# A change to a kernel

A Trainium2 kernel in raw Bass. Each change is traced through the code before it is run; then its result is given, and at the end why.

## The inputs

From the reference program:

~~~python
kernel_name = 'mk_recurrent_d2_jaxref_r8_3aef9d'
~~~

The reference program's inputs, by name, type and shape:

~~~text
L0_attn_hidden_states: float32 [8, 512, 128]
L0_attn_W_q: float32 [128, 128]
L0_attn_W_k: float32 [128, 128]
L0_attn_W_v: float32 [128, 128]
L0_attn_W_b: float32 [128, 4]
L0_attn_conv_w_q: float32 [128, 4]
L0_attn_conv_w_k: float32 [128, 4]
L0_attn_conv_w_v: float32 [128, 4]
L0_attn_fir_short_w: float32 [4, 32, 3]
L0_attn_fir_long_w: float32 [4, 32, 31]
L0_attn_W_fuse1: float32 [512, 256]
L0_attn_b_fuse1: float32 [256]
L0_attn_W_fuse2: float32 [256, 16]
L0_attn_b_fuse2: float32 [16]
L0_attn_others_log_tau: float32 [4]
L0_attn_norm_w: float32 [32]
L0_attn_W_o: float32 [128, 128]
L0_ffn_gate_w: float32 [128, 8]
L0_ffn_gate_b: float32 [8]
L0_ffn_w1: float32 [8, 128, 512]
L0_ffn_b1: float32 [8, 512]
L0_ffn_w2: float32 [8, 512, 128]
L0_ffn_b2: float32 [8, 128]
L0_ffn_ws1: float32 [128, 512]
L0_ffn_bs1: float32 [512]
L0_ffn_ws2: float32 [512, 128]
L0_ffn_bs2: float32 [128]
L1_attn_Wq: float32 [128, 128]
L1_attn_bq: float32 [128]
L1_attn_Wk: float32 [128, 128]
L1_attn_bk: float32 [128]
L1_ffn_bn_gamma: float32 [128]
L1_ffn_bn_beta: float32 [128]
L1_ffn_w_q: float32 [2048, 128]
L1_ffn_keys_p: float32 [8, 32, 2, 128]
L1_ffn_down: float32 [8192, 128]
L1_ffn_up: float32 [8192, 128]
~~~

## The kernel

This version passes the check below. Parts that the changes do not touch are left out, as marked.

~~~python
from contextlib import ExitStack
import numpy as np
import concourse.bass as bass
from concourse import mybir
F32 = mybir.dt.float32
U32 = mybir.dt.uint32
I32 = mybir.dt.int32
ALU = mybir.AluOpType
ACT = mybir.ActivationFunctionType
AX = mybir.AxisListType
NB, L, D = 8, 512, 128
TOK = NB * L
P = 128
TPB = L // P
NT = TOK // P
H, DK = 4, 32
C = 32
NCH = L // C
ITEMS = NB * NCH
PADV = 30
VW = PADV + L
E, HID = 8, 512
NX = E + 1
MB = HID // P
MT = 2
TT = MT * P
NTL = (2 * TOK + E * (TT - 1)) // TT
NTH = TOK // TT
# ... lines 29 to 34 stand in the diff
EB = NE // P
EPS = 1e-5
MIN_FLOOR, MAX_FLOOR = 0.01, 0.1
CREDIT = 2
def shape_constants():
# ... lines 40 to 42 left out
    parts = [
# ... lines 44 to 51 stand in the diff
        np.broadcast_to(np.tile(np.arange(NTH) * TT, E)[None, :], (P, E * NTH)),
        np.broadcast_to((np.arange(E)[None, :] < np.arange(E)[:, None]).reshape(1, E * E), (P, E * E)),
        np.broadcast_to(np.repeat(np.arange(NTL), E)[None, :], (P, NTL * E)),
# ... lines 55 to 61 stand in the diff
SMALLS, SMALL = {}, 0
for _n, _w in (("cw", 12), ("fs", 3), ("fl", 31), ("bf1", 2), ("nw", 1), ("b1", NX * MB), ("bq", 1), ("bk", 1),
# ... lines 64 to 66 left out
def gated_two_layer_kernel(nc, a, out):
    ctx = ExitStack()
    with ctx:
# ... lines 70 to 73 left out
        con = sb("con", [P, NCONST])
# ... lines 75 to 88 left out
        acc = sb("acc", [P, NT, D])
# ... lines 90 to 95 left out
        RA = sb("RA", [P, NT * D])
        RK = sb("RK", [P, ITEMS * 2 * C])
        RV = sb("RV", [P, NB * VW])
        RF = sb("RF", [P, 2 * TOK])
        RW = sb("RW", [P, 2 * NX * HID])
        RH = sb("RH", [P, 2 * MB * L])
        RP = sb("RP", [P, H * 16 * 16])
        RT = sb("RT", [P, 2 * L])
        RS = sb("RS", [P, 3 * NB * C])
        beta_it = sb("beta_it", [P, H, C])
        gl = sb("gl", [P, NT, E])
        banks = ctx.enter_context(nc.psum_tensor("bank", [P, 8 * 512], F32))
        pb = [banks[:, i * 512:(i + 1) * 512] for i in range(8)]
# ... lines 109 to 114 stand in the diff
        def col(name, n=None):
# ... lines 116 to 119 left out
        dT = RA[:, :].rearrange("p (b l) -> p b l", b=NB)
        kq = RK[:, :].rearrange("p (n s c) -> p n s c", s=2, c=C)
# ... lines 122 to 133 left out
        xg = RH[:, 2048:3072].rearrange("p (r q d) -> p r q d", r=EWN, q=MT)
        xgT = RH[:, 3072:3584].rearrange("p (r l) -> p r l", r=2)
        yE = RH[:, 3584:4096].rearrange("p (r q d) -> p r q d", r=2, q=MT)
        eb2 = eb2_t[:, :].rearrange("p (k d) -> p k d", k=EWN)
# ... lines 138 to 144 stand in the diff
        def S(name):
            if name not in s:
                s[name] = sem(name)
            return s[name]
        block = ctx.enter_context(nc.Block())
        x_d = a["x"].rearrange("(b q p) d -> b p q d", p=P, q=TPB)
        out_d = out.rearrange("(b q p) d -> b p q d", p=P, q=TPB)
# ... lines 152 to 158 stand in the diff
                b = pair * 2
# ... lines 160 to 183 left out
        kt = RT[:, :].rearrange("p (r n c) -> p r n c", r=2, n=NCH)
        cst = RA[:, 0:2 * NCH * 3 * C].rearrange("p (r n s c) -> p r n s c", r=2, n=NCH, s=3)
        blocks4 = blocks.rearrange("p (h c) -> p h c", h=H)
        vtok = vT[:, :, PADV:VW]
# ... lines 188 to 204 stand in the diff
        TH = TPB * H
        others = RH[:, 6 * L:6 * L + 3 * TH].rearrange("p (t h c) -> p t h c", h=H, c=3)
        osum, pval, pscale = (RH[:, 6 * L + k * TH:6 * L + (k + 1) * TH].rearrange("p (t h) -> p t h", h=H)
# ... lines 208 to 219 left out
        FIRS = [("s", 0), ("l", 0), ("s", 1), ("l", 1), ("s", 2)] + [("l", k) for k in range(2, 31)]
        FB = 13
# ... lines 222 to 230 stand in the diff
            body(NB, 0, False, True, True, False)
            body(NB + 1, 1, False, False, True, False)
        HP = 2
        diag = RA[:, :].rearrange("p (h x) -> p h x", h=H)[:, :, 0:C * C:C + 1]
        def substitute(eng, hs, done, prod_at, k0):
# ... lines 236 to 257 stand in the diff
            parts = len(loaded)
            for k in range(parts):
                dve.wait_ge(S(loaded[k]), 16)
                with dve.Fori(k * NB // parts, (k + 1) * NB // parts) as b:
# ... lines 262 to 676 left out
        def _(sp):
# ... lines 678 to 715 left out
            def tile_next(j):
                if j + EWN < NTL:
                    sp.wait_ge(S("ye_mm"), j + 1)
                    expert_of(j + EWN)
                    weights_in(j + EWN)
                if j + EWN < NTL:
                    sp.wait_ge(S("xt_mm"), j + 1)
                    sp.wait_ge(S(f"ld_xg{j % 2}"), 16 * ((j + 2) // 2 + 1))
                    rows_in(j + EWN)
                sp.wait_ge(S("ye_ready"), j + 1)
                sp.dma_start(ys_d[j * TT:(j + 1) * TT].rearrange("(q p) d -> p q d", p=P), yE[:, j % 2]).then_inc(S(f"ys_out{j % 2}"), 16)
            def chunk_out(b):
                r = b % 2
                sp.wait_ge(S("gram_v"), (b + 1) * TPB + TPB)
# ... lines 730 to 736 stand in the diff
                    sp.wait_ge(S("scattered"), 16 * 2 * NT)
                    for j in range(EWN):
# ... lines 739 to 742 left out
# ... lines 743 to 772 stand in the diff
                sp.dma_start(xr, x_d[bass.ds(b, 1)].squeeze(0)).then_inc(S("ld_xr"), 16)
            sync_layer1(sp)
        @block.gpsimd
        def _(pool):
# ... lines 777 to 779 left out
            pool.memset(RS[:, :], 0.0).then_inc(S("zeros"), 1)
# ... lines 781 to 789 left out
            for b in range(NB):
                for q in range(TPB):
                    pool.wait_ge(S("nrm_done"), b + 1 + CREDIT)
                    pool.wait_ge(S("gram_mm"), b * TPB + (q + 1))
                    pool.tensor_tensor(
                        KX[:, q % 2].rearrange("p n (h c) -> p n h c", h=H),
                        kq[:, b * NCH + q * 4:b * NCH + q * 4 + 4, 0, :].unsqueeze(2).to_broadcast([P, 4, H, C]),
                        blocks4.unsqueeze(1).to_broadcast([P, 4, H, C]), ALU.mult).then_inc(S("kx_ready"), 1)
# ... lines 798 to 817 stand in the diff
                    pool.wait_ge(S("mixed"), 4 * (n - 3))
# ... lines 819 to 826 stand in the diff
                    pool.wait_ge(S("ys_out0"), 16 * ((NTL + 1) // 2))
                    pool.wait_ge(S("ys_out1"), 16 * (NTL // 2))
# ... lines 829 to 836 stand in the diff
                pool.tensor_tensor(mC[:, 0], mC[:, 0], mC[:, 1], ALU.add).then_inc(S("fz_add"), 1)
# ... lines 838 to 851 stand in the diff
            pe.sem_inc(S("nrm_half"), 2 * CREDIT)
            pe.wait_ge(S("ld_const"), 80)
            for b0 in range(0, NB, 2):
                for r in range(2):
                    pe.wait_ge(S("xn_ready"), b0 + (r + 1))
                    pe.wait_ge(S("xT_ready"), b0 + (r + 1))
# ... lines 858 to 862 left out
            with pe.Fori(0, NB // 2) as pair:
                b0 = pair * 2
# ... lines 865 to 907 left out
            def body(b, r, conv_on, norm_on, products_on, experts_on):
# ... lines 909 to 940 left out
            pe.wait_ge(S("ha_ready"), NB * MB + 2)
            pe.wait_ge(S("ya_out"), NB + CREDIT)
            def rows_turn(j, bank):
# ... lines 944 to 951 stand in the diff
            def tile_hidden(j, b0):
                pe.wait_ge(S(f"ld_ew{j % EWN}"), 64 * (j // EWN + 1))
                pe.wait_ge(S("xt_ready"), j + 1)
                for m in range(MB):
                    if j >= 1:
                        ahead = 2 if j < NTB else 1
                        if j >= ahead:
                            pe.wait_ge(S("he_ready"), (j - ahead) * MB + 2 * (m // 2) + 2)
# ... lines 960 to 962 left out
            def tile_out(j, bank):
                pe.wait_ge(S("he_ready"), (j + 1) * MB)
                if j >= 1:
                    pe.wait_ge(S("ye_ready"), j)
                for q in range(MT):
                    y = bank[:, q * P:(q + 1) * P]
                    pe.matmul(y, ones[0:1, :], eb2[:, j % EWN, :], start=True, stop=False)
                    for m in range(MB):
                        mm = pe.matmul(y, hE[:, h_slot(j), m, q * P:(q + 1) * P], ew2[:, j % EWN, m, :],
                                       start=False, stop=(m == MB - 1))
                mm.then_inc(S("ye_mm"), 1)
            rows_turn(0, pb[6])
            for j in range(NTB):
                if j + 1 < NTB:
                    rows_turn(j + 1, pb[6])
                tile_hidden(j, 2 * (j % 2))
# ... lines 979 to 1026 stand in the diff
                    if k % 3 == 0:
                        rows_turn(j, pb[5])
# ... lines 1029 to 1048 stand in the diff
                    mm = pe.matmul(pb[m][:, :], wf1[:, k, m * P:(m + 1) * P], srcs[k], start=(k == 0), stop=(k == 3))
# ... lines 1050 to 1076 left out
            def body(b, r, gate, paths_on, out_on, _):
                if gate:
                    fuse_hidden(b, 0)
                if out_on:
                    mean_square(b - 2)
                if gate:
                    fuse_hidden(b, 1)
                if paths_on:
                    path_weights(b - 1, 1 - r)
                if gate:
# ... lines 1087 to 1093 stand in the diff
        def _(act):
            act.sem_inc(S("xT_ready"), CREDIT)
            act.sem_inc(S("beta_done"), CREDIT)
# ... lines 1097 to 1106 stand in the diff
            act.sem_inc(S("fz_rt"), 1)
# ... lines 1108 to 1110 left out
            with act.Fori(0, NB // 2) as pair:
                b0 = pair * 2
# ... lines 1113 to 1153 left out
            def nrm_root(b, r):
                act.wait_ge(S("nrm_done"), b + CREDIT)
                for k in range(2):
                    act.wait_ge(S("nrm_half"), 2 * b + (k + 1 + 2 * CREDIT))
                    op = act.activation(rn[:, k * L:(k + 1) * L], pb[(7, 2)[k]][:, :], ACT.Sqrt, bias=eps6)
                op.then_inc(S("nrm_rt"), 1)
            def kv_copy(b, r):
                act.wait_ge(S("k_turned"), b + 1)
                act.wait_ge(S("nrm_done"), b + 1 + CREDIT)
                act.sem_inc(S("mark"), 1)
# ... lines 1164 to 1174 stand in the diff
                if experts_on:
                    hidden(b)
                if isinstance(b, int) and b == 0:
                    act.wait_ge(S("topk"), 7)
                    act.activation(tw[:, 2, :], tw[:, 2, :], ACT.Exp).then_inc(S("top_e"), 1)
                if products_on:
                    kv_copy(b - 2, r)
                if norm_on:
                    nrm_root(b - 1, 1 - r)
                if experts_on:
                    shared_back(b, r)
# ... lines 1186 to 1192 stand in the diff
                if j >= 2:
# ... lines 1194 to 1200 stand in the diff
                for m in range(MB):
                    act.wait_ge(S("he_mm"), j * MB + 2 * (m // 2) + 2)
                    act.activation(hE[:, h_slot(j), m, :], pb[b0 + m // 2][:, (m % 2) * TT:(m % 2 + 1) * TT],
                                   ACT.Gelu, bias=eb1[:, j % EWN, m:m + 1]).then_inc(S("he_ready"), 1)
            def tile_back(j, bank):
                act.wait_ge(S("ye_mm"), j + 1)
                if j >= 2:
                    act.wait_ge(S(f"ys_out{j % 2}"), 16 * (j // 2))
                act.activation(yE[:, j % 2].rearrange("p q d -> p (q d)"), bank[:, 0:TT],
                               ACT.Copy).then_inc(S("ye_ready"), 1)
            act.wait_ge(S("ya_mm"), NB + 1)
            rows_back(0, pb[6])
            for j in range(NTB):
                if j + 1 < NTB:
                    rows_back(j + 1, pb[6])
                tile_hidden(j, 2 * (j % 2))
# ... lines 1217 to 1229 stand in the diff
                    if k % 3 == 0:
                        rows_back(j, pb[5])
# ... lines 1232 to 1257 stand in the diff
                if m == 0:
                    act.wait_ge(S("fl_mm"), b + 1)
                act.activation(hidT[:, r, m, :], pb[m][:, :], ACT.Gelu, bias=col("bf1", m)).then_inc(S("fh_ready"), 1)
            def exponentials(b):
                act.wait_ge(S("fg"), b * FG + 3)
                act.activation(others, others, ACT.Exp).then_inc(S("fg_e"), 1)
                act.activation(pval, lg[:, bass.ds(b * TPB, TPB), :, 3], ACT.Exp, scale=-1.0).then_inc(S("fg_e"), 1)
            def path_spread(b, r):
                act.wait_ge(S("pg_ready"), b + 1)
                act.wait_ge(S("fp_mm"), b + 1)
                act.activation(
                    Pst[:, r].rearrange("p q c (h d) -> p (q c h) d", h=H),
                    PG[:, bass.ds(b * TPB, TPB)].rearrange("p t c h -> p (t c h)").unsqueeze(2).to_broadcast([P, 64, DK]),
                    ACT.Copy).then_inc(S("fp_ready"), 1)
# ... lines 1272 to 1275 left out
            def root(b):
# ... lines 1277 to 1282 stand in the diff
                if out_on:
                    squares(b - 2, r)
                if gate:
                    fuse_gelu(b, r, 0)
                if out_on:
                    root(b - 2)
                if paths_on:
                    path_spread(b - 1, 1 - r)
# ... lines 1291 to 1299 stand in the diff
            dve.sem_inc(S("gl_done"), CREDIT)
            dve.sem_inc(S("conv_tap"), CONVC)
            dve.sem_inc(S("nrm_done"), CREDIT)
# ... lines 1303 to 1311 stand in the diff
# ... lines 1312 to 1315 left out
            dve.wait_ge(S("xn_turned"), CREDIT)
# ... lines 1317 to 1321 left out
            with dve.Fori(0, NB // 2) as pair:
                b0 = pair * 2
# ... lines 1324 to 1365 left out
            def taps(b, r):
                dve.wait_ge(S("conv_evac"), b + 1 + CREDIT)
                dve.wait_ge(S("silu_done"), b + 1)
                for k in range(4):
                    for c3 in range(3):
                        tap, src, dst = col("cw", c3 * 4 + k), pads[:, r, c3, k:k + L], cacc[:, r, c3, :]
# ... lines 1372 to 1377 left out
            def nrm_apply(b, r):
# ... lines 1379 to 1381 left out
# ... lines 1382 to 1391 stand in the diff
                    dve.wait_ge(S("gram_mm"), b * TPB + (q + 1 + CREDIT))
                    bank = pb[(3, 6, 5, 3)[q]][:, 0:8 * C].rearrange("p (n c) -> p n c", n=4)
                    dve.tensor_tensor(cst[:, r, q * 4:q * 4 + 4, 0:2, :].rearrange("p n s c -> p n (s c)"),
                                      bank[:, :, 0:2 * C], masks.unsqueeze(1).to_broadcast([P, 4, 2 * C]),
                                      ALU.mult).then_inc(S("gram_v"), 1)
            def route():
# ... lines 1398 to 1415 left out
                for k in range(5):
                    d = 1 << k
                    src, dst = run[1 - k % 2], run[k % 2]
# ... lines 1419 to 1452 left out
            def body(b, r, conv_on, norm_on, products_on, experts_on):
                if conv_on:
                    taps(b, r)
                if isinstance(b, int) and b == 0:
                    route()
                if products_on:
                    turn(b - 2, r)
                    mask_products(b - 2, r)
                if norm_on:
                    nrm_apply(b - 1, 1 - r)
# ... lines 1463 to 1473 left out
            def early_taps(b):
                at = {}
                for done in range(FA):
                    kind, k = FIRS[done]
                    final_tap = kind not in [x[0] for x in FIRS[done + 1:FA]]
                    part = pb[5 if kind == "s" else 7][:, :]
                    dst = (firs if kind == "s" else firl)[:, b, :] if final_tap else part
                    off = PADV - 2 + k if kind == "s" else k
                    src = vT[:, b, off:off + L]
# ... lines 1483 to 1490 left out
                    op.then_inc(S("fir"), 1)
# ... lines 1492 to 1496 left out
            substitute(dve, slice(HP, H), S("subst_v"), RT[:, 0:(H - HP) * 256], 0)
# ... lines 1498 to 1509 stand in the diff
                for j in range(first, first + count):
                    if j > 0:
                        dve.wait_ge(S("fir"), FA * NB + n * FB + j)
                    elif half:
                        dve.wait_ge(S("fir"), FA * NB + (n - NB + 1) * FB)
                    k = FIRS[FA + half * FB + j][1]
                    dve.scalar_tensor_tensor(dst, vT[:, b, k:k + L], col("fl", k), dst,
                                             ALU.mult, ALU.add).then_inc(S("fir"), 1)
            def mix(n):
                dve.wait_ge(S(f"y_back{n % 4}"), 64 * (n // 4 + 1))
                for k in range(2):
                    for q in range(2):
# ... lines 1522 to 1548 stand in the diff
                tiles = bass.ds(b * TPB, TPB)
                dve.wait_ge(S("fl_mm"), b + 1 + CREDIT)
# ... lines 1551 to 1608 left out
            def body(b, r, gate, paths_on, out_on, _):
                if paths_on:
                    gate_weights(b - 1)
                if out_on:
                    rms_norm(b - 2, r)
                if paths_on:
                    weigh(b - 1)
# ... lines 1616 to 1625 stand in the diff
# ... lines 1626 to 1654 left out
~~~

## The check

Each version is built for the chip and then run in the instruction-level simulator with its race detector on. The run must end, and the outputs must be finite and agree with the reference within bounds. A version can fail by a data race, a semaphore race, a deadlock, NaN or inf, wrong values, a read of memory that it has not written, or a refusal by the build. The simulator fills memory that was never written with NaN and refuses most reads of bytes that still belong to an earlier tile.

## Change 1, to the kernel above

~~~diff
--- before.py
+++ after.py
@@ -29,6 +29,7 @@
 EWN = 4
 SCAT0 = 24
 NTB = 23
+ONE_SLOT = NTB - 4
 ROUTED = 25
 PH, NK, PK = 8, 32, 8
 NE = NK * NK
@@ -44,8 +45,9 @@
         p == c,
         p // C == c // C,
         np.ones((P, P)),
-        -1.0 * (i > p % C),
+        -1.0 * (i < p % C),
         i >= p % C,
+        i == p % C,
         np.broadcast_to(np.arange(E)[None, :] - E, (P, E)),
         np.full((P, 1), 1e-6), np.full((P, 1), EPS),
         p < c,
@@ -55,7 +57,8 @@
     ]
     return np.ascontiguousarray(np.concatenate([np.asarray(x, np.float32) for x in parts], 1))
 O_ID, O_BLK, O_ONE, O_GRAM, O_LOC = 0, P, 2 * P, 3 * P, 3 * P + C
-O_IOTA = O_LOC + C
+O_EYE = O_LOC + C
+O_IOTA = O_EYE + C
 O_E6, O_E5, NCONST = O_IOTA + E, O_IOTA + E + 1, O_IOTA + E + 2
 O_THR, O_LESS, O_TILE = P, P + E * NTH, P + E * NTH + E * E
 NROUTE = O_TILE + NTL * E
@@ -109,6 +112,7 @@
         ident = con[:, O_ID:O_ID + P]
         blocks = con[:, O_BLK:O_BLK + P]
         ones = con[:, O_ONE:O_ONE + P]
+        eye = con[:, O_EYE:O_EYE + C]
         iota_e = con[:, O_IOTA:O_IOTA + E]
         eps6 = con[:, O_E6:O_E6 + 1]
         eps5 = con[:, O_E5:O_E5 + 1]
@@ -138,7 +142,7 @@
         beta_d = nc.dram_tensor("beta_d", (H, ITEMS, C), F32, kind="Internal").ap()
         gram_d = nc.dram_tensor("gram_d", (ITEMS, H, C, C), F32, kind="Internal").ap()
         inv_d = nc.dram_tensor("inv_d", (ITEMS, H, C, C), F32, kind="Internal").ap()
-        lv_d = nc.dram_tensor("lv_d", (P, ITEMS, 2, C), F32, kind="Internal").ap()
+        klv_d = nc.dram_tensor("klv_d", (P, ITEMS, 3, C), F32, kind="Internal").ap()
         xs_d = nc.dram_tensor("xs_d", (NTL * TT, D), F32, kind="Internal").ap()
         ys_d = nc.dram_tensor("ys_d", (NTL * TT, D), F32, kind="Internal").ap()
         s = {}
@@ -152,7 +156,7 @@
         def seq(b, n=L):
             return bass.ds(b * n, n)
         def h_slot(j):
-            return j % 2 if j < NTB else 0
+            return j % 2 if j < ONE_SLOT else 0
         def staggered(eng, lead, follow):
             lead(0, 0)
             with eng.Fori(0, (NB - 2) // 2) as pair:
@@ -188,17 +192,18 @@
         tw = scal[:, 0:4 * NT].rearrange("p (n t) -> p n t", n=4)
         itau = scal[:, 4 * NT:4 * NT + H]
         SW = NB * P
-        Wn = RW[:, 0:SW].rearrange("p (b c) -> p b c", b=NB)
-        Kb = RW[:, SW:3 * SW].rearrange("p (r b c) -> p r b c", r=2, b=NB)
-        Ub = RW[:, 3 * SW:4 * SW].rearrange("p (b c) -> p b c", b=NB)
-        yg = RW[:, 4 * SW:8 * SW].rearrange("p (s q k d) -> p s q k d", s=8, q=2, k=2)
+        Kb = RW[:, 0:2 * SW].rearrange("p (r b c) -> p r b c", r=2, b=NB)
+        Vb = RW[:, 2 * SW:4 * SW].rearrange("p (r b c) -> p r b c", r=2, b=NB)
+        yg = [RW[:, 4 * SW:8 * SW].rearrange("p (s q k d) -> p s q k d", s=8, q=2, k=2),
+              RK[:, 0:4 * SW].rearrange("p (s q k d) -> p s q k d", s=8, q=2, k=2)]
         Gb = [x.rearrange("p (b c) -> p b c", b=NB) for x in (RT[:, :], RW[:, 8 * SW:9 * SW])]
-        lv = RH[:, 1024:2048].rearrange("p (r b s c) -> p r b s c", r=2, b=NB, s=2)
+        kl = RH[:, 1024:2048].rearrange("p (r b x) -> p r b x", r=2, b=NB)
         Sb = RP[:, 0:SW].rearrange("p (b c) -> p b c", b=NB)
-        U4 = RS[:, 0:NB * C].rearrange("p (b c) -> p b c", b=NB)
-        S4 = RS[:, NB * C:2 * NB * C].rearrange("p (b c) -> p b c", b=NB)
+        Mb = RS[:, 0:2 * NB * C].rearrange("p (b x) -> p b x", b=NB)
+        St = RS[:, 2 * NB * C:].rearrange("p (b c) -> p b c", b=NB)
         kq5 = RK[:, :].rearrange("p (b n s c) -> p b n s c", b=NB, n=NCH, s=2)
-        zero = RS[:, 2 * NB * C:]
+        tr_ps, m_ps = (pb[k][:, :].rearrange("p (b x) -> p b x", b=NB) for k in (2, 3))
+        so_ps = [pb[k][:, :].rearrange("p (b x) -> p b x", b=NB) for k in (6, 4)]
         hidT = RH[:, 0:4 * L].rearrange("p (r m l) -> p r m l", r=2, m=2)
         lg = RH[:, 4 * L:5 * L].rearrange("p (t h c) -> p t h c", t=NT, h=H)
         PG = RH[:, 5 * L:6 * L].rearrange("p (t c h) -> p t c h", t=NT, c=4)
@@ -222,9 +227,16 @@
         FA = len(FIRS) - FB * NCH // NB
         EARLY = 3
         LATE = 13
-        def over_stages(eng, body):
+        TAIL = [[NTB + k // 3 for k in range(4 * n, 4 * n + 4) if k % 3 == 2 and NTB + k // 3 < NTL] for n in range(NCH)]
+        def over_stages(eng, body, flat=False):
             body(0, 0, True, False, False, True)
             body(1, 1, True, True, False, True)
+            if flat:
+                for b in range(2, NB):
+                    body(b, b % 2, True, True, True, True)
+                body(NB, 0, False, True, True, False)
+                body(NB + 1, 1, False, False, True, False)
+                return
             with eng.Fori(1, NB // 2) as pair:
                 for r in range(2):
                     body(pair * 2 + r, r, True, True, True, True)
@@ -236,22 +248,22 @@
             n_h = hs.stop - hs.start
             rows_of = att[:, hs]
             scale = beta_it[:, hs, :]
-            eng.tensor_tensor(rows_of, rows_of, scale.unsqueeze(2).to_broadcast([P, n_h, C, C]),
+            eng.tensor_tensor(rows_of, rows_of, scale.unsqueeze(3).to_broadcast([P, n_h, C, C]),
                               ALU.mult).then_inc(done, 1)
             for j in range(1, C - 1):
                 n = C - 1 - j
-                prod = prod_at[:, 0:n_h * j * n].rearrange("p (h k i) -> p h k i", h=n_h, k=j)
+                prod = prod_at[:, 0:n_h * j * n].rearrange("p (h i k) -> p h i k", h=n_h, k=j)
                 eng.wait_ge(done, k0 + 2 * j - 1)
-                eng.tensor_tensor(prod, rows_of[:, :, j, j + 1:C].unsqueeze(2).to_broadcast([P, n_h, j, n]),
-                                  rows_of[:, :, 0:j, j].unsqueeze(3).to_broadcast([P, n_h, j, n]),
+                eng.tensor_tensor(prod, rows_of[:, :, j + 1:C, j].unsqueeze(3).to_broadcast([P, n_h, n, j]),
+                                  rows_of[:, :, j, 0:j].unsqueeze(2).to_broadcast([P, n_h, n, j]),
                                   ALU.mult).then_inc(done, 1)
                 eng.wait_ge(done, k0 + 2 * j)
-                eng.tensor_tensor(rows_of[:, :, 0:j, j + 1:C], rows_of[:, :, 0:j, j + 1:C], prod,
+                eng.tensor_tensor(rows_of[:, :, j + 1:C, 0:j], rows_of[:, :, j + 1:C, 0:j], prod,
                                   ALU.add).then_inc(done, 1)
             eng.wait_ge(done, k0 + 2 * C - 3)
             eng.tensor_scalar(diag[:, hs], diag[:, hs], 1.0, None, ALU.add).then_inc(done, 1)
             eng.wait_ge(done, k0 + 2 * C - 2)
-            eng.tensor_tensor(rows_of, rows_of, scale.unsqueeze(3).to_broadcast([P, n_h, C, C]),
+            eng.tensor_tensor(rows_of, rows_of, scale.unsqueeze(2).to_broadcast([P, n_h, C, C]),
                               ALU.mult).then_inc(S("inv_ready"), 1)
         def moments(dve, x, sems, loaded):
             v, var, std, done = sems
@@ -730,7 +742,9 @@
                 sp.wait_ge(S("v_turned"), (b + 1) * TPB + TPB)
                 sp.dma_start(gram_d[b * NCH:(b + 1) * NCH].rearrange("n h j i -> (h j) n i"),
                              cst[:, r, :, 0, :]).then_inc(S(f"cst_out{r}"), 16)
-                sp.dma_start(lv_d[:, b * NCH:(b + 1) * NCH], cst[:, r, :, 1:3, :]).then_inc(S(f"cst_out{r}"), 16)
+                sp.dma_start(klv_d[:, b * NCH:(b + 1) * NCH, 1:3, :], cst[:, r, :, 1:3, :]).then_inc(S(f"cst_out{r}"), 16)
+                sp.wait_ge(S("k_turned"), b + 1 + CREDIT)
+                sp.dma_start(klv_d[:, b * NCH:(b + 1) * NCH, 0, :], kt[:, r]).then_inc(S(f"cst_out{r}"), 16)
             for b in range(NB):
                 if b == NB - 1:
                     sp.wait_ge(S("route"), ROUTED)
@@ -743,30 +757,41 @@
                         weights_in(j)
                 chunk_out(b)
             for r in range(2):
-                sp.wait_ge(S(f"cst_out{r}"), 16 * NB + 32)
-            sp.wait_ge(S("k_turned"), NB + CREDIT)
+                sp.wait_ge(S(f"cst_out{r}"), 24 * NB + 48)
             sp.dma_start(att[:, :, :, :], gram_d).then_inc(S("ld_att"), 16)
-            for j in range(NTB):
-                tile_next(j)
-            sp.wait_ge(S("inv_out"), 16)
-            sp.wait_ge(S("scan_zero"), 3)
-            inv_n = inv_d.rearrange("(b n) h j i -> n h j b i", b=NB)
-            lv_n = lv_d.rearrange("p (b n) s c -> p b n s c", b=NB)
-            def chunk_in(n, r):
-                sp.wait_ge(S("sc_u"), n + 1)
+            inv_n = inv_d.rearrange("(b n) h i j -> n h i b j", b=NB)
+            klv_n = klv_d.rearrange("p (b n) s c -> n p b s c", b=NB)
+            def keys_in(n, r):
+                sp.dma_start(kl[:, r].rearrange("p b (s c) -> p b s c", s=2), klv_n[n, :, :, 0:2]).then_inc(S(f"ld_lv{r}"), 16)
+            def values_in(n, r):
+                for h in range(H):
+                    sp.dma_start(Vb[h * C:(h + 1) * C, r, :, h * C:(h + 1) * C],
+                                 klv_n[n, h * C:(h + 1) * C, :, 2]).then_inc(S(f"ld_vs{r}"), 16)
+            def inverse_in(n, r):
                 for h in range(H):
                     sp.dma_start(Gb[r][h * C:(h + 1) * C, :, h * C:(h + 1) * C],
                                  inv_n[n, h]).then_inc(S(f"ld_g{r}"), 16)
-                sp.wait_ge(S("sc_o"), n + 1)
-                sp.dma_start(lv[:, r], lv_n[:, :, n]).then_inc(S(f"ld_lv{r}"), 16)
-            chunk_in(0, 0)
-            chunk_in(1, 1)
-            for n in range(NCH):
-                for k in range(4 * n, 4 * n + 4):
-                    if k % 4 == 3 and n + 2 < NCH:
-                        chunk_in(n + 2, n % 2)
-                    if k % 3 == 2 and NTB + k // 3 < NTL:
-                        tile_next(NTB + k // 3)
+            for j in range(NTB):
+                tile_next(j)
+                if j == 2:
+                    sp.wait_ge(S("scan_zero"), 3)
+                    values_in(0, 0)
+                    values_in(1, 1)
+                if j == ONE_SLOT - 1:
+                    keys_in(0, 0)
+                    keys_in(1, 1)
+            sp.wait_ge(S("inv_out"), 16)
+            for n in range(2, NCH + 1):
+                if n < NCH:
+                    sp.wait_ge(S("sc_m"), n - 1)
+                    inverse_in(n, n % 2)
+                    sp.wait_ge(S("sc_k"), n - 1)
+                    keys_in(n, n % 2)
+                if n >= 3:
+                    sp.wait_ge(S("sc_kv"), n - 2)
+                    values_in(n - 1, (n - 1) % 2)
+                for k in TAIL[n - 2]:
+                    tile_next(k)
             sp.wait_ge(S("sc_o"), NCH + CREDIT)
             with sp.Fori(0, NB) as b:
                 sp.wait_ge(S("x1_done"), b + 1)
@@ -798,20 +823,32 @@
                     n = SCAT0 + 2 * (b * TPB + q)
                     for m in range(n, min(n + 2, 2 * NT)):
                         scatter(m)
+            pool.wait_ge(S("nrm_done"), NB + CREDIT)
+            pool.wait_ge(S("nrm_half"), 2 * NB + 2 * CREDIT)
+            pool.memset(Vb[:, 0], 0.0).then_inc(S("scan_zero"), 1)
+            pool.memset(Vb[:, 1], 0.0).then_inc(S("scan_zero"), 1)
+            pool.memset(Gb[1], 0.0).then_inc(S("scan_zero"), 1)
             pool.wait_ge(S("ld_att"), 16)
             pool.wait_ge(S("beta_in"), 16)
             substitute(pool, slice(0, HP), S("subst"), RP[:, 0:HP * 256], 0)
             pool.wait_ge(S("inv_ready"), 2)
             pool.dma_start(inv_d, att[:, :, :, :]).then_inc(S("inv_out"), 16)
-            pool.wait_ge(S("gram_a"), NB + CREDIT)
             pool.memset(Gb[0], 0.0).then_inc(S("scan_zero"), 1)
-            pool.memset(Gb[1], 0.0).then_inc(S("scan_zero"), 1)
-            pool.memset(zero, 0.0).then_inc(S("scan_zero"), 1)
+            pool.wait_ge(S("scan_zero"), 4)
+            pool.wait_ge(S("inv_out"), 16)
+            inv_n = inv_d.rearrange("(b n) h i j -> n h i b j", b=NB)
+            for n in range(2):
+                for h in range(H):
+                    pool.dma_start(Gb[n][h * C:(h + 1) * C, :, h * C:(h + 1) * C],
+                                   inv_n[n, h]).then_inc(S("inv_out"), 16)
+                pool.wait_ge(S("inv_out"), 16 + 64 * (n + 1))
             def keys_spread(n):
-                pool.wait_ge(S("sc_s"), n + 1)
+                pool.wait_ge(S(f"ld_lv{n % 2}"), 16 * (n // 2 + 1))
+                if n >= 2:
+                    pool.wait_ge(S("sc_kv"), n - 1)
                 pool.tensor_tensor(
                     Kb[:, n % 2].rearrange("p b (h c) -> p b h c", h=H),
-                    kq5[:, :, n:n + 1, 0, :].to_broadcast([P, NB, H, C]),
+                    kl[:, n % 2, :, 0:C].unsqueeze(2).to_broadcast([P, NB, H, C]),
                     blocks4.unsqueeze(1).to_broadcast([P, NB, H, C]), ALU.mult).then_inc(S("sc_k"), 1)
             def gathers(n):
                 if n >= 4:
@@ -819,8 +856,9 @@
                 for q in range(2):
                     for k in range(2):
                         col_ = k * NT + 2 * n + q
-                        pool.indirect_dma_start(yg[:, n % 8, q, k, :], None, ys_d,
+                        pool.indirect_dma_start(yg[n // 8][:, n % 8, q, k, :], None, ys_d,
                                                 bass.IndirectOffsetOnAxis(ap=slot[:, col_:col_ + 1], axis=0)).then_inc(S(f"y_back{n % 4}"), 16)
+            pool.wait_ge(S("ya_mm"), NB + 1)
             for n in range(NCH):
                 keys_spread(n)
                 if n == LATE:
@@ -829,8 +867,9 @@
                 if n >= LATE:
                     gathers(2 * (n - LATE))
                     gathers(2 * (n - LATE) + 1)
-            for n in range(2 * (NCH - LATE), NCH):
+            for n in range(2 * (NCH - LATE), 8):
                 gathers(n)
+            pool.wait_ge(S("sc_o"), NCH + CREDIT)
             def fuse_sum(b, r):
                 pool.wait_ge(S("fz_mul"), 4 * (b + 1) + 1)
                 pool.wait_ge(S("fz_n"), b + 1)
@@ -838,14 +877,15 @@
                 pool.tensor_tensor(mC[:, 2], mC[:, 2], mC[:, 3], ALU.add).then_inc(S("fz_add"), 1)
                 pool.wait_ge(S("fz_add"), 3 * b + 2 + 3)
                 pool.tensor_tensor(oT[:, r], mC[:, 0], mC[:, 2], ALU.add).then_inc(S("fz_add"), 1)
-            with pool.Fori(0, NB // 2) as pair:
-                b0 = pair * 2
-                for r in range(2):
-                    fuse_sum(b0 + r, r)
+            for b in range(NB):
+                if b < 4:
+                    gathers(8 + 2 * b)
+                    gathers(9 + 2 * b)
+                fuse_sum(b, b % 2)
             pool_layer1(pool)
         @block.tensor
         def _(pe):
-            for n in ("xn_turned", "gate_mm", "gram_mm", "fl_mm", "fp_mm", "sc_u", "sc_s", "sc_o"):
+            for n in ("xn_turned", "gate_mm", "gram_mm", "fl_mm", "fp_mm", "sc_o"):
                 pe.sem_inc(S(n), CREDIT)
             for n in ("ya_mm", "fz_ms", "fz_wo"):
                 pe.sem_inc(S(n), 1)
@@ -944,8 +984,6 @@
                 pe.wait_ge(S(f"ld_xg{j % 2}"), 16 * (j // 2 + 1))
                 if j >= 1:
                     pe.wait_ge(S("xt_ready"), j)
-                    if j >= NTB:
-                        pe.wait_ge(S("ye_ready"), j)
                 for q in range(MT):
                     mm = pe.transpose(bank[:, q * P:(q + 1) * P], xg[:, j % EWN, q, :], ident)
                 mm.then_inc(S("xt_mm"), 1)
@@ -979,48 +1017,41 @@
                 if j > 0:
                     tile_out(j - 1, pb[4])
             tile_out(NTB - 1, pb[4])
-            pe.wait_ge(S("he_ready"), MB * NTB)
-            pe.wait_ge(S("xt_ready"), NTB)
-            pe.wait_ge(S("ye_ready"), NTB)
-            pe.wait_ge(S("scan_zero"), 3)
-            pe.wait_ge(S("fir"), FA * NB)
-            pe.matmul(pb[7][:, 0:NB * C], blocks, zero, start=True, stop=False, skip_group_check=True)
-            def step_w(n, r):
+            def step_m(n, r):
+                if n < 2:
+                    pe.wait_ge(S("inv_out"), 16 + 64 * (n + 1))
+                else:
+                    pe.wait_ge(S(f"ld_g{r}"), 64 * (n // 2))
+                pe.wait_ge(S(f"ld_lv{r}"), 16 * (n // 2 + 1))
+                if n > 0:
+                    pe.wait_ge(S("sc_mb"), n)
+                for b in range(NB):
+                    mm = pe.matmul(m_ps[:, b, :], Gb[r][:, b, :], kl[:, r, b, :], start=True, stop=True)
+                mm.then_inc(S("sc_m"), 1)
+            def step_kv(n, r):
+                pe.wait_ge(S("sc_mb"), n + 1)
                 pe.wait_ge(S("sc_k"), n + 1)
-                pe.wait_ge(S(f"ld_g{r}"), 64 * (n // 2 + 1))
-                pe.wait_ge(S("sc_wn"), n + 1)
+                if n > 0:
+                    pe.wait_ge(S("sc_tr"), n)
                 for b in range(NB):
-                    mm = pe.matmul(pb[2 + b // 4][:, (b % 4) * P:(b % 4 + 1) * P], Kb[:, r, b, :], Gb[r][:, b, :],
-                                   start=True, stop=True)
-                mm.then_inc(S("sc_w"), 1)
-            def step_u(n, r):
-                pe.wait_ge(S(f"ld_lv{r}"), 16 * (n // 2 + 1))
-                pe.wait_ge(S("sc_u4"), n + 1)
+                    mm = pe.matmul(tr_ps[:, b, :], Kb[:, r, b, :], Mb[:, b, :], start=True, stop=True)
+                mm.then_inc(S("sc_km"), 1)
+                pe.wait_ge(S(f"ld_vs{r}"), 64 * (n // 2 + 1))
+                if n >= 2:
+                    pe.wait_ge(S("sc_oe"), n - 1 + CREDIT)
+                    pe.wait_ge(S("sc_sb"), 2 * n - 1)
                 for b in range(NB):
-                    if b == 0:
-                        pe.wait_ge(S("sc_wn"), n + 2)
-                        pe.wait_ge(S("sc_s4"), n + 1)
-                    o = pb[6][:, b * C:(b + 1) * C]
-                    pe.matmul(o, Gb[r][:, b, :], lv[:, r, b, 1, :], start=True, stop=False)
-                    mm = pe.matmul(o, Wn[:, b, :], S4[:, b, :], start=False, stop=True)
-                mm.then_inc(S("sc_u"), 1)
-            def step_s(n, r):
-                pe.wait_ge(S("sc_u4"), n + 2)
+                    mm = pe.matmul(so_ps[r][:, b, :], Vb[:, r, b, :], Mb[:, b, :], start=(b == 0), stop=False,
+                                   skip_group_check=True)
+                mm.then_inc(S("sc_kv"), 1)
+            def step_so(n, r):
+                pe.wait_ge(S("sc_sb"), 2 * n + 1)
+                pe.wait_ge(S("sc_tr"), n + 1)
                 for b in range(NB):
-                    mm = pe.matmul(pb[7][:, b * C:(b + 1) * C], Kb[:, r, b, :], U4[:, b, :],
-                                   start=False, stop=False, skip_group_check=True)
-                mm.then_inc(S("sc_s"), 1)
-            def step_o(n, r):
-                pe.wait_ge(S("sc_ub"), n + 2)
-                pe.wait_ge(S("sc_sb"), n + 1)
-                pe.wait_ge(S("sc_oe"), n + CREDIT)
-                for b in range(NB):
-                    o = pb[4][:, b * C:(b + 1) * C]
-                    pe.matmul(o, Sb[:, b, :], kq5[:, b, n, 1, :],
-                              start=True, stop=False)
-                    mm = pe.matmul(o, Ub[:, b, :], lv[:, r, b, 0, :], start=False, stop=True)
+                    mm = pe.matmul(so_ps[r][:, b, :], Sb[:, b, :],
+                                   kq5[:, b, n].rearrange("p s c -> p (s c)"), start=False, stop=(b == NB - 1),
+                                   skip_group_check=True)
                 mm.then_inc(S("sc_o"), 1)
-            step_w(0, 0)
             def tile_part(k):
                 j = NTB + k // 3
                 if j < NTL:
@@ -1029,20 +1060,29 @@
                     elif k % 3 == 1:
                         tile_hidden(j, 0)
                     else:
-                        tile_out(j, pb[5])
+                        tile_out(j, pb[7])
+            pe.wait_ge(S("he_ready"), MB * NTB)
+            step_m(0, 0)
+            pe.wait_ge(S("xt_ready"), NTB)
+            step_kv(0, 0)
+            step_m(1, 1)
+            pe.wait_ge(S("ye_ready"), NTB)
+            pe.wait_ge(S("fir"), FA * NB)
             for n in range(NCH):
-                step_u(n, n % 2)
+                r = n % 2
+                step_so(n, r)
                 tile_part(4 * n)
                 if n + 1 < NCH:
-                    step_w(n + 1, 1 - n % 2)
+                    step_kv(n + 1, 1 - r)
                 tile_part(4 * n + 1)
-                step_s(n, n % 2)
+                if n + 2 < NCH:
+                    step_m(n + 2, r)
                 tile_part(4 * n + 2)
-                step_o(n, n % 2)
                 tile_part(4 * n + 3)
             pe.wait_ge(S("sc_oe"), NCH + CREDIT)
             def fuse_hidden(b, m):
                 pe.wait_ge(S("fh_ready"), 2 * b + (m + 1))
+                pe.wait_ge(S("fir"), b * FB + (FA * NB + 9 * FB))
                 srcs = [xT[:, seq(b)], firs[:, bass.ds(b, 1), :].squeeze(1), firl[:, bass.ds(b, 1), :].squeeze(1),
                         dT[:, bass.ds(b, 1), :].squeeze(1)]
                 for k in range(4):
@@ -1087,7 +1127,6 @@
                     fuse_logits(b, r)
                 if out_on:
                     project_out(b - 2)
-            pe.wait_ge(S("sc_s4"), NCH + 1)
             over_stages(pe, body)
             tensor_layer1(pe)
         @block.scalar
@@ -1097,10 +1136,7 @@
             act.sem_inc(S("conv_evac"), CREDIT)
             act.sem_inc(S("silu_done"), CREDIT)
             act.sem_inc(S("nrm_rt"), CREDIT)
-            act.sem_inc(S("gram_a"), CREDIT)
             act.sem_inc(S("ya_out"), CREDIT)
-            act.sem_inc(S("sc_wn"), 1)
-            act.sem_inc(S("sc_u4"), 1)
             act.sem_inc(S("sc_oe"), CREDIT)
             act.sem_inc(S("ha_ready"), 2)
             act.sem_inc(S("fh_ready"), CREDIT)
@@ -1164,11 +1200,11 @@
                 act.activation(kv_in[r][:, 0], kq[:, bass.ds(b * NCH, NCH), 0, :], ACT.Copy)
                 act.activation(kv_in[r][:, 1].rearrange("p n c -> p (n c)"), vtok[:, bass.ds(b, 1), :].squeeze(1),
                                ACT.Copy).then_inc(S("kv_in"), 1)
-            def keys_back(b, r):
+            def eye_in(b):
                 act.wait_ge(S("gram_mm"), (b + 1) * TPB + CREDIT)
-                act.wait_ge(S("k_turned"), b + 1 + CREDIT)
                 act.sem_inc(S("mark"), 1)
-                act.activation(kq[:, bass.ds(b * NCH, NCH), 0, :], kt[:, r], ACT.Copy).then_inc(S("gram_a"), 1)
+                act.activation(kq[:, bass.ds(b * NCH, NCH), 0, :], eye.unsqueeze(1).to_broadcast([P, NCH, C]),
+                               ACT.Copy).then_inc(S("eye_in"), 1)
             def body(b, r, conv_on, norm_on, products_on, experts_on):
                 if conv_on:
                     conv_in(b, r)
@@ -1186,7 +1222,7 @@
                 if conv_on:
                     conv_out(b, r)
                 if products_on:
-                    keys_back(b - 2, r)
+                    eye_in(b - 2)
             over_stages(act, body)
             def rows_back(j, bank):
                 act.wait_ge(S("xt_mm"), j + 1)
@@ -1194,7 +1230,7 @@
                     act.wait_ge(S("he_mm"), (j - 1) * MB)
                 act.activation(xgT[:, j % 2, :], bank[:, 0:TT], ACT.Copy).then_inc(S("xt_ready"), 1)
             def tile_hidden(j, b0):
-                if j >= NTB:
+                if j >= ONE_SLOT:
                     act.wait_ge(S("ye_mm"), j)
                 elif j >= 2:
                     act.wait_ge(S("ye_mm"), j - 1)
@@ -1217,13 +1253,6 @@
                 if j > 0:
                     tile_back(j - 1, pb[4])
             tile_back(NTB - 1, pb[4])
-            def weights_back(n):
-                act.wait_ge(S("sc_w"), n + 1)
-                act.wait_ge(S("sc_u"), n + CREDIT)
-                for k in range(2):
-                    op = act.activation(Wn[:, 4 * k:4 * k + 4, :].rearrange("p b c -> p (b c)"), pb[2 + k][:, :],
-                                        ACT.Copy, scale=-1.0)
-                op.then_inc(S("sc_wn"), 1)
             def tile_part(k):
                 j = NTB + k // 3
                 if j < NTL:
@@ -1232,26 +1261,26 @@
                     elif k % 3 == 1:
                         tile_hidden(j, 0)
                     else:
-                        tile_back(j, pb[5])
-            weights_back(0)
+                        tile_back(j, pb[7])
+            def m_back(n):
+                act.wait_ge(S("sc_m"), n + 1)
+                if n > 0:
+                    act.wait_ge(S("sc_kv"), n)
+                act.activation(Mb.rearrange("p b x -> p (b x)"), pb[3][:, :], ACT.Copy).then_inc(S("sc_mb"), 1)
+            m_back(0)
+            m_back(1)
             for n in range(NCH):
-                act.wait_ge(S("sc_u"), n + 1 + CREDIT)
-                act.wait_ge(S("sc_s"), n + CREDIT)
-                act.wait_ge(S("sc_ub"), n + 1)
-                act.activation(U4.rearrange("p b c -> p (b c)"), pb[6][:, 0:NB * C], ACT.Copy).then_inc(S("sc_u4"), 1)
+                act.wait_ge(S("sc_o"), n + 1 + CREDIT)
+                if n + 1 < NCH:
+                    act.wait_ge(S("sc_sb"), 2 * n + 2)
+                act.activation(dT[:, :, n * C:(n + 1) * C], so_ps[n % 2][:, :, C:2 * C],
+                               ACT.Copy).then_inc(S("sc_oe"), 1)
                 tile_part(4 * n)
-                if n + 1 < NCH:
-                    weights_back(n + 1)
                 tile_part(4 * n + 1)
-                act.wait_ge(S("sc_s"), n + 1 + CREDIT)
-                act.wait_ge(S("sc_sb"), n + 1)
-                act.activation(S4.rearrange("p b c -> p (b c)"), pb[7][:, 0:NB * C], ACT.Copy).then_inc(S("sc_s4"), 1)
+                if n + 2 < NCH:
+                    m_back(n + 2)
                 tile_part(4 * n + 2)
-                act.wait_ge(S("sc_o"), n + 1 + CREDIT)
-                act.activation(dT[:, :, n * C:(n + 1) * C], pb[4][:, 0:NB * C].rearrange("p (b c) -> p b c", b=NB),
-                               ACT.Copy).then_inc(S("sc_oe"), 1)
                 tile_part(4 * n + 3)
-            act.wait_ge(S("sc_sb"), NCH)
             act.activation(itau, rows[:, 16:20], ACT.Exp, scale=-1.0).then_inc(S("itau"), 1)
             def fuse_gelu(b, r, m):
                 act.wait_ge(S("fh_mm"), 2 * b + (m + 1))
@@ -1277,6 +1306,10 @@
                 act.wait_ge(S("fz_ms"), b + 2)
                 act.wait_ge(S("fz_n"), b + 2)
                 act.activation(rr, pb[7][:, :], ACT.Sqrt, scale=1.0 / DK, bias=eps5).then_inc(S("fz_rt"), 1)
+            def gate_half(k):
+                act.wait_ge(S("mixed"), (k + 1) * NT)
+                half = acc[:, k * (NT // 2):(k + 1) * (NT // 2), :]
+                act.activation(half, half, ACT.Silu).then_inc(S("g_ready"), 1)
             def body(b, r, gate, paths_on, out_on, _):
                 if paths_on:
                     exponentials(b - 1)
@@ -1291,9 +1324,10 @@
                 if gate:
                     fuse_gelu(b, r, 1)
                 if isinstance(b, int) and b == 1:
-                    act.wait_ge(S("mixed"), 2 * NT)
-                    act.activation(acc[:, :, :], acc[:, :, :], ACT.Silu).then_inc(S("g_ready"), 1)
-            over_stages(act, body)
+                    gate_half(0)
+                if isinstance(b, int) and b == 5:
+                    gate_half(1)
+            over_stages(act, body, flat=True)
             scalar_layer1(act)
         @block.vector
         def _(dve):
@@ -1303,9 +1337,8 @@
             dve.sem_inc(S("gram_v"), TPB)
             dve.sem_inc(S("v_turned"), TPB)
             dve.sem_inc(S("k_turned"), CREDIT)
-            dve.sem_inc(S("cst_out0"), 32)
-            dve.sem_inc(S("cst_out1"), 32)
-            dve.sem_inc(S("sc_ub"), 1)
+            dve.sem_inc(S("cst_out0"), 48)
+            dve.sem_inc(S("cst_out1"), 48)
             dve.sem_inc(S("fl_done"), 1)
             dve.sem_inc(S("fz_n"), CREDIT)
             dve.sem_inc(S("fz_add"), 3)
@@ -1382,10 +1415,9 @@
                 dve.tensor_tensor(RK[:, seq(b, 2 * L)], RK[:, seq(b, 2 * L)], rn,
                                   ALU.mult).then_inc(S("nrm_done"), 1)
             def turn(b, r):
-                dve.wait_ge(S(f"cst_out{r}"), 16 * b + (32 - 16 * r))
+                dve.wait_ge(S(f"cst_out{r}"), 24 * b + (48 - 24 * r))
                 dve.wait_ge(S("kv_in"), b + 1)
                 dve.transpose(cst[:, r, :, 2, :], kv_in[r][:, 1]).then_inc(S("v_turned"), TPB)
-                dve.wait_ge(S("gram_a"), b + 1)
                 dve.transpose(kt[:, r], kv_in[r][:, 0]).then_inc(S("k_turned"), 1)
             def mask_products(b, r):
                 for q in range(TPB):
@@ -1498,12 +1530,20 @@
             for b in range(EARLY, NB):
                 early_taps(b)
             dve.wait_ge(S("inv_ready"), 2)
-            dve.memset(S4, 0.0).then_inc(S("sc_s4"), 1)
             dve.memset(Sb, 0.0).then_inc(S("sc_sb"), 1)
-            def spread(dst, src):
-                return dve.tensor_tensor(dst.rearrange("p b (h c) -> p b h c", h=H),
-                                         src.unsqueeze(2).to_broadcast([P, NB, H, C]),
-                                         blocks4.unsqueeze(1).to_broadcast([P, NB, H, C]), ALU.mult)
+            dve.wait_ge(S("eye_in"), NB)
+            def state_back(n):
+                dve.wait_ge(S("sc_o"), n + 1 + CREDIT)
+                dve.transpose(St, so_ps[n % 2][:, :, 0:C]).then_inc(S("sc_sb"), 1)
+                dve.wait_ge(S("sc_sb"), 2 * n + 2)
+                dve.tensor_tensor(Sb.rearrange("p b (h c) -> p b h c", h=H),
+                                  St.unsqueeze(2).to_broadcast([P, NB, H, C]),
+                                  blocks4.unsqueeze(1).to_broadcast([P, NB, H, C]), ALU.mult).then_inc(S("sc_sb"), 1)
+            def step_back(n):
+                dve.wait_ge(S("sc_km"), n + 1)
+                dve.tensor_tensor(kq5[:, :, n].rearrange("p b s c -> p b (s c)"),
+                                  kq5[:, :, n].rearrange("p b s c -> p b (s c)"), tr_ps,
+                                  ALU.subtract).then_inc(S("sc_tr"), 1)
             def add_taps(n, first, count):
                 b, half = n % NB, n // NB
                 dst = firl[:, b, :]
@@ -1522,27 +1562,25 @@
                         t = 2 * n + q
                         if k == 1:
                             dve.wait_ge(S("mixed"), 4 * n + q + 1)
-                        dve.scalar_tensor_tensor(acc[:, t, :], yg[:, n % 8, q, k, :], tw[:, k, t:t + 1], acc[:, t, :],
+                        dve.scalar_tensor_tensor(acc[:, t, :], yg[n // 8][:, n % 8, q, k, :], tw[:, k, t:t + 1], acc[:, t, :],
                                                  ALU.mult, ALU.add).then_inc(S("mixed"), 1)
-            def step(n):
-                if n > 0:
-                    dve.wait_ge(S("sc_s4"), n + 1)
-                    dve.wait_ge(S("sc_o"), n + CREDIT)
-                    spread(Sb, S4).then_inc(S("sc_sb"), 1)
-                add_taps(n, 0, 4)
-                dve.wait_ge(S("sc_u4"), n + 2)
-                spread(Ub, U4).then_inc(S("sc_ub"), 1)
-                add_taps(n, 4, FB - 4)
+            step_back(0)
             dve.wait_ge(S("fir"), FA * NB)
             dve.wait_ge(S("topk"), 14)
             dve.wait_ge(S("ya_out"), NB + CREDIT)
             for n in range(NCH):
-                step(n)
-                if n >= LATE:
-                    for k in range(4 * (n - LATE), 4 * (n - LATE) + 4):
-                        mix(k)
-            for k in range(4 * (NCH - LATE), NCH):
+                if n + 1 < NCH:
+                    state_back(n)
+                add_taps(n, 0, 4)
+                if n + 1 < NCH:
+                    step_back(n + 1)
+                add_taps(n, 4, FB - 4)
+                if n > LATE:
+                    mix(2 * (n - LATE) - 2)
+                    mix(2 * (n - LATE) - 1)
+            for k in range(2 * (NCH - LATE) - 2, 8):
                 mix(k)
+            dve.wait_ge(S("mixed"), 32)
             paths = [firs, firl, dT, vtok]
             b3 = [P, TPB, H, 3]
             def gate_logits(b):
@@ -1616,10 +1654,13 @@
                 if gate:
                     gate_logits(b)
                 if out_on:
-                    dve.wait_ge(S("g_ready"), 1)
+                    dve.wait_ge(S("g_ready"), 1 if b < 6 else 2)
                     gated_residual(b - 2)
+                if 2 <= b < 6:
+                    mix(4 + 2 * b)
+                    mix(5 + 2 * b)
             dve.wait_ge(S("itau"), 1)
-            over_stages(dve, body)
+            over_stages(dve, body, flat=True)
             vector_layer1(dve)
 def kernel(**inputs):
     import concourse.bacc as bacc
~~~

### Trace

1. Hunks in order.
- `ONE_SLOT = 19`.
- Gram mask flipped to `i < p % C`, new `eye` constant (32 columns), `O_IOTA` shifted.
- `lv_d` becomes `klv_d` with 3 slots.
- `h_slot` switches at 19.
- RW, RH and RS are carved anew: Kb 0:2048, Vb 2048:4096, yg[0] 4096:8192, Gb[1] 8192:9216, kl RH 1024:2048, Mb RS 0:512, St RS 512:768. yg[1] is RK 0:4096.
- PSUM: tr bank 2, m bank 3, so banks 6 and 4. Tail tile output moves to bank 7.
- `over_stages` gains `flat`.
- `substitute` is transposed.
- SP: third chunk DMA, new load order, TAIL.
- Pool: early memsets, inverse loads, gathers split.
- PE, ACT and DVE: the scan is rewritten. `gate_half` is added, and mixes move into the fusion stages.

2. Constants. `parts` order is gram, loc, eye, iota, and the offsets O_GRAM, O_LOC, O_EYE, O_IOTA follow it. The masks slice of 2C still covers gram and loc. Growth is 128 bytes per partition, and the total cannot be formed.

3. Algebra of the inverse. The masked matrix is A[j,i] for i<j, scaled by beta per row (`unsqueeze(3)`). Step j adds X[i,j]*X[j,k] for i>j, k<j. Column j is still raw and row j is already final, so this gives (I-A)^-1. The final `unsqueeze(2)` scales columns. The counter reaches 1+2*30=61=2C-3 before the diagonal. The product needs at most 2*15*16=480 of 512 columns.

4. Algebra of the scan. A matmul gives `lhsT.T @ rhs`. Gb holds T with rows i, so M = T^T [K | L]. tr = K^T M, and kq5 becomes [eye | q] - tr. Bank so = V^T M + S^T([eye | q] - tr): columns 0:32 are the next state transposed, columns 32:64 the output. The 32x32 transpose and block mask rebuild Sb with key rows. Shapes agree: [P,8,64] throughout, and Vb blocks are [32,8,32]. Does the bank accumulate correctly with `start=(b == 0)`? The Trainium skill's page on PSUM says the first flag clears the bits of the whole bank in the written quadrants. The other seven outputs then overwrite on disjoint columns, and `step_so` adds. That is correct.

5. Chunk outputs. Three DMAs give 48 per chunk, four chunks per r. Turn(0) needs 48, turn(1) 24+24=48, turn(2) 96; the final wait is 24*8+48=240=48+192. Removing `gram_a` from `turn` leaves kt guarded by `cst_out`, since its reader is now the third DMA. `kv_copy` still waits `k_turned`. `eye_in` waits `gram_mm` for all four quarters of b, so kq's keys are no longer read, and DVE waits `eye_in` 8.

6. hE slot 1 against kl. Tiles 19 onward use slot 0. `keys_in` follows `tile_next(18)`, which waits `ye_ready` 19; tile 17, the last in slot 1, was read before that. ACT at j=19 waits `ye_mm` 19. PE reaches `tile_out(18)` after `tile_hidden(19)`, whose he_ready wait is for tile 17. No cycle.

7. Banks at the hand-over. Bank 3 is written after `he_ready` 92, bank 6 after `xt_ready` 23, bank 4 after `ye_ready` 23, and banks 5 and 7 after `fir` FA*NB. In the tail, `rows_turn` on bank 5 waits `xt_ready` j, and `tile_out` on bank 7 waits `ye_ready` j. The dropped wait belonged to the shared bank.

8. Two readers of one so bank: do ACT and DVE collide? The transpose raises `sc_sb` to 2n+2 and ACT waits exactly 2n+2. At n=15 only ACT reads. Reuse by `step_kv(n)` waits `sc_oe` n-1+2 and `sc_sb` 2n-1, the full end of step n-2. The bank is free.

9. Other scan buffers. `step_m(n)` waits `sc_mb` n. `m_back(n)` waits `sc_kv` n, so Mb is no longer read. `step_kv(n)` waits `sc_tr` n for bank 2. St is rewritten after `sc_o` n+1+CREDIT, behind `sc_sb` 2n+1, which is the previous St reader. Sb is rewritten after the same `sc_o`.

10. Loads. Pool loads Gb for n=0,1 after `scan_zero` 4 and `inv_out` 16, and waits 80 before the second batch, so PE's 80 and 144 are unambiguous. n=2 waits `ld_g0` 64, n=4 waits 128. `keys_in(2)` waits `sc_m` 1 and `sc_k` 1, both readers of kl. `values_in(15)` waits `sc_kv` 14, which is step 13. Kb(n) waits `sc_kv` n-1.

11. Deadlock trips. PE at n: so(n), kv(n+1), m(n+2). SP at loop value n+2 issues the inverse and keys of n+2 and the values of n+1 before TAIL[n], so any tile of parts 4n..4n+3 has its predecessors fed. The last tile, 38, is part 47, n=11, SP value 13. Pool waits for `ys_out` at n=13 after spreading keys 13, which SP issued before TAIL[11]. It proceeds. TAIL[15] is empty because parts end at 47.

12. Gathers and mixes. Pool n=13,14,15 gathers 0-5, then 6 and 7. DVE mixes 0,1 at n=14, 2,3 at n=15, then 4..7, reaching 32. gathers(4) needs mixed 4, available at DVE n=14. In fusion, Pool b=0 gathers 8,9 and b=2 gathers 12,13 (needs 36, 40). DVE stage 2 mixes 8,9 before Pool's fuse_sum(2) is needed at stage 4. Pool b=3 needs 44, 48 from stage 3. Stage 5 ends at 64.

13. `gate_half(0)` waits 32, tiles 0-15. `gate_half(1)` waits 64 at ACT stage 5, after both gelus and `path_spread` that DVE stage 5 depends on. Residuals for batches 0-3 use `g_ready` 1; stage 6 waits 2. No cycle. `flat` gives integer b for `2 <= b < 6`.

14. yg[1] over RK: Pool waits `sc_o` NCH+CREDIT, after the last kq5 read. Whether a fusion scratch lies in RK 0:4096 is in left-out lines. The same holds for what occupied RW 2048:4096 before the early memset, which waits `nrm_done` and the final `nrm_half` of 20.

15. `fuse_hidden` waits FA*NB+(b+9)*13. For b=0 that is through n=8, the second half of batch 0; for b=7 it is all 16 steps.

16. Weighing. No printed line yields a fault. The riskiest new access is the early Vb memset together with yg[1] in RK, closed as far as printed by `nrm_half` 20 and `sc_o` NCH+CREDIT. The double read of the so bank is closed by `sc_sb` 2n+2. A data race through a left-out alias is the leading alternative. The forecast is that the version passes.

Verdict before the run: it passes the check (chance of passing: 77 in 100).

### Result

The version passed the check.

## Why change 1 passed

A near version failed with a data race:

~~~text
PsumBankConflict: PSUM bank conflict (core 0): Activation READ(bank) and the earlier DVE READ(bank) both use PSUM bank 6, partitions 0-31, and nothing orders them: the earlier instruction is DVE instruction #410 and engine Activation is only synchronized with DVE instructions through #409.
Prior Instruction I-10872 : DVE StreamTranspose wait:S[sc_o]>=3 out=[dt.float32@RS_set+512:[[768, 128], [1, 256]]] in=[dt.float32@bank_set+3072:[[4096, 128], [64, 8], [1, 32]]]  update:S[sc_sb]++1
[cut]
~~~

From that version to this one:

~~~diff
--- before.py
+++ after.py
@@ -1272,4 +1272,6 @@
             for n in range(NCH):
                 act.wait_ge(S("sc_o"), n + 1 + CREDIT)
+                if n + 1 < NCH:
+                    act.wait_ge(S("sc_sb"), 2 * n + 2)
                 act.activation(dT[:, :, n * C:(n + 1) * C], so_ps[n % 2][:, :, C:2 * C],
                                ACT.Copy).then_inc(S("sc_oe"), 1)
~~~

The likeliest break is that two engines read one PSUM bank after each scan step. When `step_so(n)` raises `sc_o`, DVE runs `dve.transpose(St, so_ps[n % 2][:, :, 0:C])` and Activation copies columns `C:2 * C` of the same bank into `dT`. In the near version both wait only for PE's `sc_o`, which does not order them against each other.

The near version shows this at n=0. Its StreamTranspose waits `sc_o` >= 3, which is 0+1+CREDIT, and reads `bank_set+3072`, the start of bank 6. The Activation read of bank 6 was known to follow DVE only through #409, not #410.

The only differing lines are `if n + 1 < NCH:` and `act.wait_ge(S("sc_sb"), 2 * n + 2)`. The memset gives `sc_sb` 1, and each `state_back` adds two, so its transpose brings the count to 2n+2. At n=15 `state_back` is not called, so the skipped wait is not needed.

Reuse is covered as well: `step_kv(n)`, for n >= 2, waits for `sc_oe` n-1+CREDIT and `sc_sb` 2n-1, both readers of step n-2.

The rule comes from the message, and the Trainium skill's PSUM page agrees: reads against reads collide in one bank and quadrant, disjoint columns included. By that page the unordered form could collide on the chip (not run).

The trace in hindsight. Step 8 decided it: it asked whether DVE and Activation collide in a so bank, and closed that with `sc_sb` 2n+2 and the n=15 exception. The near run confirms that this wait is necessary. Step 16 ranked the Vb memset and yg[1] as riskier than the shared bank. Step 14 left the earlier use of RW 2048:4096 and possible fusion scratch in RK 0:4096 to left-out lines; the pass settles, for the simulator only, that no race was found there. Recounted and standing: `cst_out` 240, `inv_out` 80 and 144, last tile 38 in part 47, `mixed` 32 and 64.

To carry over. When a change packs two results into one PSUM bank and different engines read them out, look for a wait between the two readers, even on disjoint columns, and check its count on the first step and on a last step that has one reader.
